# Macaron block: tree-routed feed-forward layers around causal latent attention with rotary embedding

A Trainium2 kernel in Tile, and a series of changes to it. Each change is traced through the code, then its result is given.

`ffn` routes each token through a binary tree, scatters token rows into DRAM buffers grouped by leaf block, runs the leaf matmuls group by group, and gathers the results by slot index. `attention` walks 16 units (four batches, four head groups) of 12 steps each: `largest` takes score maxima, `guard` folds them into the queries, `weights` follows ten steps later, and `weigh` one step after that. `prepare`, `level` and `finish` are generators resumed between those steps. Attention splits PSUM into six `big` and two `sm` tiles, which is all eight banks that the Trainium skill's page "PSUM — Partial Sum Buffer" lists per partition. The framework derives the waits from tile accesses in code order, and a tile takes one of its tag's slots at its first write.

## The inputs

The reference program's inputs, by name, type and shape:

~~~text
L0_attn_x: float32 [4, 1024, 256]
L0_attn_wq: float32 [256, 256]
L0_attn_w_down: float32 [256, 128]
L0_attn_wk_up: float32 [128, 256]
L0_attn_wv_up: float32 [128, 256]
L0_attn_wo: float32 [256, 256]
L0_ffn_q_nw: float32 [255, 256]
L0_ffn_q_nb: float32 [255]
L0_ffn_q_w1: float32 [256, 256, 16]
L0_ffn_q_b1: float32 [256, 16]
L0_ffn_q_w2: float32 [256, 16, 256]
L0_ffn_q_b2: float32 [256, 256]
L0_ffn_k_nw: float32 [255, 256]
L0_ffn_k_nb: float32 [255]
L0_ffn_k_w1: float32 [256, 256, 16]
L0_ffn_k_b1: float32 [256, 16]
L0_ffn_k_w2: float32 [256, 16, 256]
L0_ffn_k_b2: float32 [256, 256]
L0_ffn_v_nw: float32 [255, 256]
L0_ffn_v_nb: float32 [255]
L0_ffn_v_w1: float32 [256, 256, 16]
L0_ffn_v_b1: float32 [256, 16]
L0_ffn_v_w2: float32 [256, 16, 256]
L0_ffn_v_b2: float32 [256, 256]
L0_ffn_f_nw: float32 [255, 256]
L0_ffn_f_nb: float32 [255]
L0_ffn_f_w1: float32 [256, 256, 16]
L0_ffn_f_b1: float32 [256, 16]
L0_ffn_f_w2: float32 [256, 16, 256]
L0_ffn_f_b2: float32 [256, 256]
~~~

## The kernel

This version passes the check below. Parts that the changes do not touch are left out, as marked.

~~~python
import math
from contextlib import ExitStack, contextmanager
from itertools import chain, islice
import numpy as np
import concourse.bacc as bacc
import concourse.bass as bass
import concourse.tile as tile
from concourse import mybir
from concourse._compat import with_exitstack
from concourse.bass_utils import run_bass_kernel_spmd
from concourse.bass_types import dram_disjoint_views
from concourse.masks import make_identity, make_upper_triangular
F32 = mybir.dt.float32
BF16 = mybir.dt.bfloat16
I32 = mybir.dt.int32
AF = mybir.ActivationFunctionType
ALU = mybir.AluOpType
AX = mybir.AxisListType
PSUM = bass.MemoryType.PSUM
DRAM = bass.MemoryType.DRAM
P = 128
B, T, E = 4, 1024, 256
NTOK = B * T
NT = NTOK // P
TPB = T // P
KC = E // P
DEPTH = 8
NODES = 2**DEPTH - 1
LEAVES = 2**DEPTH
LW = 16
EPB = P // LW
NBLK = LEAVES // EPB
BLK_LEVEL = 5
NGRP = (NTOK - NBLK) // P + NBLK
GCOL = 64
NSLOT = NGRP * P
FFFS = ("q", "k", "v", "f")
XW = E + 1
GT = 4
GTOK = GT * P
H = 16
HD = E // H
HPAD = 32
LAT = E // 2
PAGE = 64
NEG = -1.0e30
C_JC, C_G, C_B, C_N2, C_EID, C_PID = 0, 32, 96, 128, 256, 257
C_COLS = 258
def bc(ap, axis, n):
    v = ap.unsqueeze(axis)
    shape = list(v.shape)
    shape[axis] = n
    return v.to_broadcast(shape)
@with_exitstack
def macaron_kernel(ctx: ExitStack, tc: tile.TileContext, a: dict, out: bass.AP):
    nc = tc.nc
    const = ctx.enter_context(tc.tile_pool(name="const", bufs=1))
    resid = ctx.enter_context(tc.tile_pool(name="resid", bufs=1))
    dram = ctx.enter_context(tc.tile_pool(name="dram", bufs=1, space=DRAM))
    psum = {}
    @contextmanager
    def banks(pairs, singles, few=0):
        with ExitStack() as es:
            for key, bufs in (("two", pairs), ("big", singles), ("sm", few)):
                if bufs:
                    psum[key] = es.enter_context(
                        tc.tile_pool(name=f"p{key}", bufs=bufs, space=PSUM, reuse_waits="tile")
                    )
            if not few:
                psum["sm"] = psum["big"]
            yield
    n_psum = [0]
    def bank(key, shape):
        n_psum[0] += 1
        tag = "big" if psum[key] is psum["big"] else key
        return psum[key].tile(shape, F32, tag=tag, name=f"{key}{n_psum[0]}")
    def two(shape):
        return bank("two", shape)
    def big(shape):
        return bank("big", shape)
    def sm(shape):
        return bank("sm", shape)
    xres = resid.tile([P, NT, E], F32, name="xres")
    moments = [resid.tile([P, NT, 2], F32, name=f"moments{i}") for i in range(2)]
    xn = None
    ident = const.tile([P, P], F32, name="ident")
    make_identity(nc, ident)
    tri = const.tile([P, P], BF16, name="tri")
    make_upper_triangular(nc, tri, 1.0, diag=False)
    ones = const.tile([P, P], BF16, name="ones")
    nc.gpsimd.memset(ones, 1.0)
    cst = const.tile([P, C_COLS], F32, name="cst")
    nc.sync.dma_start(cst, a["cst"])
    pid = cst[:, C_PID : C_PID + 1]
    eid = const.tile([P, P], F32, name="eid")
    for e in range(EPB):
        nc.vector.memset(eid[:, e * LW : (e + 1) * LW], float(e))
    nwT = const.tile([P, KC, len(FFFS), 2 * P], F32, name="nwT")
    thr = const.tile([P, len(FFFS), 2], F32, name="thr")
    anc = const.tile([P, 2, LEAVES], BF16, name="anc")
    oneb = const.tile([P, 2], F32, name="oneb")
    leafs = const.tile([P, 2, NBLK + 2], BF16, name="leafs")
    mod32 = const.tile([P, 1], F32, name="mod32")
    with tc.tile_pool(name="nodes", bufs=2) as np_, banks(0, 8):
        nc.vector.memset(nwT[:, :, :, NODES:], 0.0)
        nc.vector.memset(thr, 0.0)
        for f, nm in enumerate(FFFS):
            pt = [sm([P, 2 * P]) for _ in range(KC)]
            for r in range(2):
                n = min(P, NODES - r * P)
                nw = np_.tile([P, E], F32, name="nw", bufs=8)
                nc.sync.dma_start(nw[:n], a[f"{nm}_nw"][r * P : r * P + n, :])
                nc.scalar.dma_start(
                    thr[:n, f, r : r + 1], a[f"{nm}_nb"][r * P : r * P + n].unsqueeze(1)
                )
                for c in range(KC):
                    nc.tensor.transpose(
                        pt[c][:, r * P : r * P + n], nw[:n, c * P : (c + 1) * P], ident[:n, :n]
                    )
            for c in range(KC):
                nc.vector.tensor_copy(nwT[:, c, f, :NODES], pt[c][:, :NODES])
        nc.vector.tensor_scalar_mul(thr, thr, -1.0)
        row = np_.tile([P, LEAVES], F32, name="row", bufs=1)
        nc.vector.tensor_scalar_mul(row[:, :P], cst[:, C_N2 : C_N2 + P], 0.5)
        nc.vector.tensor_scalar_add(row[:, P:], row[:, :P], float(P))
        num = np_.tile([P, 2], F32, name="num", bufs=1)
# ... lines 127 to 129 left out
        t1 = np_.tile([P, 1], F32, name="t1", bufs=1)
# ... lines 131 to 134 left out
        for r in range(2):
            wid = np_.tile([P, 1], F32, name="wid")
            lvl = np_.tile([P, 1], F32, name="lvl")
# ... lines 138 to 145 left out
            lo = np_.tile([P, 1], F32, name="lo")
            nc.vector.tensor_scalar_add(lo, num[:, r : r + 1], 1.0)
            nc.vector.tensor_sub(lo, lo, lvl)
            nc.vector.tensor_mul(lo, lo, wid)
            part = np_.tile([P, LEAVES], F32, name="part")
            sign = np_.tile([P, LEAVES], F32, name="sign")
            nc.vector.tensor_scalar(sign, row, lo, -1.0, ALU.is_ge, ALU.mult)
            for k, by in ((0.5, 2.0), (0.5, -1.0)):
                nc.vector.tensor_scalar(t1, wid, k, None, ALU.mult)
                nc.vector.tensor_add(lo, lo, t1)
                nc.vector.tensor_scalar(part, row, lo, by, ALU.is_ge, ALU.mult)
                nc.vector.tensor_add(sign, sign, part)
            nc.vector.tensor_copy(anc[:, r, :], sign)
        keep = np_.tile([P, 1], F32, name="keep", bufs=1)
        nc.vector.tensor_scalar(keep, pid, float(P - 1), None, ALU.is_lt)
        nc.vector.tensor_scalar(anc[:, 1, :], anc[:, 1, :], keep, None, ALU.mult)
        for r in range(2):
            pb = sm([P, 1])
# ... lines 164 to 170 left out
            by = np_.tile([P, NBLK + 1], F32, name="by")
# ... lines 172 to 174 left out
            nc.vector.tensor_sub(leafs[:, r, :NBLK], by[:, :NBLK], by[:, 1:])
            nc.vector.tensor_copy(leafs[:, r, NBLK : NBLK + 1], num[:, r : r + 1])
            blk = np_.tile([P, 1], F32, name="blk")
            nc.vector.tensor_reduce(blk, by, AX.X, ALU.add)
            nc.vector.tensor_scalar(blk, blk, -float(EPB), float(EPB), ALU.mult, ALU.add)
            nc.vector.tensor_add(leafs[:, r, NBLK + 1 :], blk, num[:, r : r + 1])
    xs, osrt = [], []
    for nm in FFFS[:3]:
        xs.append(dram.tile([NSLOT, XW], F32, name=f"xs_{nm}"))
        osrt.append(dram.tile([NSLOT, E], F32, name=f"os_{nm}"))
    xs.append(xs[0])
    osrt.append(osrt[0])
    zero = const.tile([P, XW], F32, name="zero")
    nc.vector.memset(zero, 0.0)
    def rows_moments(pool, dst, src):
        st = pool.tile([P, 6], F32, name="bn_st", tag="bn_st")
        nc.vector.bn_stats(st, src)
        nc.vector.bn_aggr(dst, st)
    def both_norms(pool, var, n):
        r = pool.tile([P, n], F32, name="ln_r", tag="ln_r")
        nc.vector.tensor_scalar_add(r, var, 1e-5)
        nc.scalar.activation(r, r, AF.Sqrt)
        nc.vector.reciprocal(r, r)
        s = pool.tile([P, n], F32, name="sd_r", tag="sd_r")
# ... lines 199 to 205 left out
    def transposed(pool, src, nm, bufs=None):
        pt = sm([P, KC, P])
        for c in range(KC):
            nc.tensor.transpose(pt[:, c, :], src[:, c * P : (c + 1) * P], ident)
        dst = pool.tile([P, KC, P], F32, name=nm, tag=nm, bufs=bufs)
        nc.scalar.copy(dst, pt)
        return dst
    def x_of(t):
        return xn[:, t, 1 : 1 + E]
    def row_of(f, t):
        lo = 1 - f % 2
        return xn[:, t, lo : lo + XW]
    def leaf_col(f):
        return 0 if f % 2 else E + 1
    def route(pool, f, t, oh, acc, leaf):
        xT = pool.tile([P, KC, GTOK], F32, name="xT", tag="xT")
        for i in range(0, GT, 2):
            pt = sm([P, KC, 2 * P])
            for k in range(2):
                for c in range(KC):
                    nc.tensor.transpose(
                        pt[:, c, k * P : (k + 1) * P], x_of(t + i + k)[:, c * P : (c + 1) * P], ident
                    )
            nc.scalar.copy(xT[:, :, i * P : (i + 2) * P], pt)
        yield
        bits = pool.tile([P, 2, GTOK], BF16, name="bits", tag="bits")
        for r in range(2):
            pl = sm([P, GTOK])
            for c in range(KC):
# ... lines 235 to 240 left out
                )
            nc.vector.tensor_scalar(bits[:, r, :], pl, thr[:, f, r : r + 1], None, ALU.is_gt)
        yield
        hot = pool.tile([P, 2, GTOK], BF16, name="hot", tag="hot")
# ... lines 245 to 272 left out
    def routes(pool, f, oh, acc, leaf, before):
        n = NT // GT
        live = {}
        before(0)
        for k in range(n + 3):
            for j in (k - 1, k - 3, k, k - 2):
                if 0 <= j < n:
                    if j == k:
                        live[k] = route(pool, f, k * GT, oh, acc, leaf)
                    next(live[j], None)
            if k + 1 < n:
                before(k + 1)
    def place(pool, oh, acc, slot, gblk, sel):
        pc = sm([P, NBLK])
        nc.tensor.matmul(pc, ones, acc[:, NT], start=True, stop=True)
        cnt = pool.tile([P, NBLK], F32, name="cnt", tag="cnt")
        nc.vector.tensor_copy(cnt, pc)
        m1 = pool.tile([P, NBLK, NT], BF16, name="m1", tag="m1")
        nc.vector.tensor_tensor(
            m1, bc(cnt, 2, NT), bc(cst[:, C_JC : C_JC + NT], 1, NBLK), ALU.is_gt
        )
        ng = pool.tile([P, NBLK], F32, name="ng", tag="ng")
        nc.vector.tensor_reduce(ng, m1, AX.X, ALU.add)
        gend = pool.tile([P, NBLK], F32, name="gend", tag="gend")
        onesf = cst[:, C_B + 1 : C_B + 2].to_broadcast([P, NBLK])
        nc.vector.tensor_tensor_scan(gend, onesf, ng, 0.0, ALU.mult, ALU.add)
        first = pool.tile([P, NBLK], F32, name="first", tag="first")
        nc.vector.tensor_sub(first, gend, ng)
        nc.vector.tensor_scalar_mul(first, first, float(P))
        for h in range(2):
            ts_ = slice(h * NT // 2, (h + 1) * NT // 2)
# ... lines 304 to 306 left out
            row = pool.tile([P, NT // 2, NBLK], F32, name="row", tag="row")
            nc.vector.tensor_tensor(row, pr, bc(first, 1, NT // 2), ALU.add)
            nc.vector.tensor_tensor(row, row, oh[:, ts_, :], ALU.mult)
            sf = pool.tile([P, NT // 2], F32, name="sf", tag="sf", bufs=2)
            nc.vector.tensor_reduce(sf, row, AX.X, ALU.add)
            nc.vector.tensor_copy(slot[h], sf)
        gb = pool.tile([P, GCOL], F32, name="gb", tag="gb")
        for h in range(2):
            gs = slice(h * GCOL // 2, (h + 1) * GCOL // 2)
            m2 = pool.tile([P, GCOL // 2, NBLK], BF16, name="m2", tag="m1")
            nc.vector.tensor_tensor(
                m2, bc(cst[:, C_G : C_G + GCOL][:, gs], 2, NBLK), bc(gend, 1, GCOL // 2), ALU.is_ge
            )
            nc.vector.tensor_reduce(gb[:, gs], m2, AX.X, ALU.add)
        nc.vector.tensor_scalar_min(gb, gb, float(NBLK - 1))
        nc.vector.tensor_copy(gblk, gb[:1, :])
        nc.vector.tensor_scalar(sel, gb[: 3 * NBLK, :], mod32[: 3 * NBLK], None, ALU.is_equal)
    def slot_of(slot, t):
        h, i = divmod(t, NT // 2)
        return slot[h][:, i : i + 1]
    def scatter(f, slot):
        views = dram_disjoint_views(xs[f], NT)
        for t in range(NT):
            nc.gpsimd.indirect_dma_start(
                out=views[t],
                out_offset=bass.IndirectOffsetOnAxis(ap=slot_of(slot, t), axis=0),
                in_=row_of(f, t),
                in_offset=None,
            )
    def load_second(pool, f):
        w2 = pool.tile([P, NBLK, E], F32, name=f"w2_{FFFS[f]}", tag="w2")
        nc.sync.dma_start(w2, a[f"{FFFS[f]}_w2"].rearrange("(b e) l d -> (e l) b d", e=EPB))
        return w2
    def load_first(pool, f, w1, b1p):
        nm = FFFS[f]
        b1 = pool.tile([3 * NBLK, P], F32, name=f"b1_{nm}", tag="b1")
        for k in range(3):
            nc.sync.dma_start(
                b1[k * NBLK : (k + 1) * NBLK, :],
                a[f"{nm}_b1"].rearrange("(b e) l -> b (e l)", e=EPB),
            )
        nc.vector.tensor_copy(b1p, b1)
# ... lines 349 to 355 left out
        def load(hf, c):
            raw = pool.tile([P, P, LW], F32, name=f"raw_{nm}{hf}{c}", tag="raw", bufs=2)
            nc.sync.dma_start(raw, a[f"{nm}_w1"][hf * P : (hf + 1) * P, c * P : (c + 1) * P])
            return raw
        raws = [load(*p) for p in part[:2]]
        yield
        for k, (hf, c) in enumerate(part):
            raw = raws.pop(0)
            dst = w1[:, c, hf * nb_half : (hf + 1) * nb_half, :].rearrange(
                "p b (e l) -> p l b e", l=LW
            )
            for l0 in range(0, LW, 4):
                pw = sm([P, 4, P])
                for l in range(4):
                    nc.tensor.transpose(pw[:, l, :], raw[:, :, l0 + l], ident)
                src = pw.rearrange("p l (b e) -> p l b e", e=EPB)
                if l0 % 8:
                    nc.vector.tensor_copy(dst[:, l0 : l0 + 4], src)
                else:
                    nc.scalar.copy(dst[:, l0 : l0 + 4], src)
                if l0 + 4 == LW and k + 2 < len(part):
                    raws.append(load(*part[k + 2]))
                yield
    PRE = 4
    REGS = 16
    def leaves(pool, f, w1, w2, b1p, sel, gblk, func):
        x0, lf = (1, 0) if f % 2 else (0, E)
        blk = {}
        def load(g):
            xg = pool.tile([P, XW], F32, name="xg", tag="xg", bufs=PRE + 2)
            nc.sync.dma_start(xg, xs[f][g * P : (g + 1) * P, :])
            return xg
        def turn(xg):
            pa = sm([P, KC, P])
            for c in range(KC):
                nc.tensor.transpose(pa[:, c, :], xg[:, x0 + c * P : x0 + (c + 1) * P], ident)
            xT = pool.tile([P, KC, P], F32, name="xgT", tag="xgT", bufs=3)
            nc.vector.tensor_copy(xT, pa)
            return xT
        def hidden(g, xg, xT):
            if g % REGS == 0:
                n = min(REGS, NGRP - g)
                _, vals = nc.values_load_multi_w_load_instructions(
                    gblk[:, g : g + n],
# ... lines 400 to 413 left out
            hm = pool.tile([P, P], F32, name="hm", tag="hm", bufs=3)
# ... lines 415 to 418 left out
        def active(hm):
            pt = sm([P, P])
            nc.tensor.transpose(pt, hm, ident)
            hid = pool.tile([P, P], F32, name="hid", tag="hid", bufs=3)
            nc.scalar.activation(hid, pt, func)
            return hid
        def result(g, hid):
            po = sm([P, E])
            nc.tensor.matmul(po, hid, w2[:, bass.ds(blk.pop(g), 1), :], start=True, stop=True)
            og = pool.tile([P, E], F32, name="og", tag="og", bufs=4)
            nc.scalar.copy(og, po)
            nc.sync.dma_start(osrt[f][g * P : (g + 1) * P, :], og)
        rows, turned, hms, hids = {}, {}, {}, {}
        for g in range(-PRE, NGRP + 4):
            if g + PRE < NGRP:
                rows[g + PRE] = load(g + PRE)
            if 0 <= g - 4:
                result(g - 4, hids.pop(g - 4))
            if 0 <= g - 1 < NGRP:
                hms[g - 1] = hidden(g - 1, rows.pop(g - 1), turned.pop(g - 1))
            if 0 <= g < NGRP:
                turned[g] = turn(rows[g])
# ... lines 441 to 444 left out
    def fetch(pool, f, t, slot, bufs=3):
        y = pool.tile([P, E], F32, name=f"y_{FFFS[f]}", tag=f"y_{FFFS[f]}", bufs=bufs)
        nc.gpsimd.indirect_dma_start(
            out=y,
            out_offset=None,
            in_=osrt[f],
            in_offset=bass.IndirectOffsetOnAxis(ap=slot_of(slot, t), axis=0),
        )
        return y
    def fetch_b2(pool, f, t, leaf, bufs=3):
        b2 = pool.tile([P, E], F32, name=f"b2_{FFFS[f]}", tag=f"b2_{FFFS[f]}", bufs=bufs)
        nc.gpsimd.indirect_dma_start(
            out=b2,
            out_offset=None,
            in_=a[f"{FFFS[f]}_b2"],
            in_offset=bass.IndirectOffsetOnAxis(ap=leaf[:, t : t + 1], axis=0),
        )
        return b2
    def score(pool, qT, kT, i):
# ... lines 464 to 473 left out
        mx = pool.tile([P, 1], F32, name="mx", tag="mx")
        nc.vector.tensor_reduce(mx, ps, AX.X, ALU.max)
        nc.vector.tensor_scalar_mul(mx, mx, -1.0 / math.sqrt(E))
        pr = pool.tile([P, T], F32, name="pr", tag="pr")
        rs = pool.tile([P, 1], F32, name="rs", tag="rs")
# ... lines 479 to 481 left out
    def weigh(pool, vb, t, pr, rs):
        pT = pool.tile([P, TPB, P], F32, name="pT", tag="pT")
# ... lines 484 to 494 left out
    def ffn(first: bool, last: bool):
        nonlocal xn
        def drain(*gens):
            for g in gens:
                for _ in g:
                    pass
        def stage(es, name, bufs, side="left"):
            return es.enter_context(
                tc.tile_pool(name=name, bufs=bufs, side=side, reuse_waits="tile")
            )
        with ExitStack() as es:
            xn = stage(es, "xnp", 1).tile([P, NT, E + 2], F32, name="xn")
            idx = stage(es, "idx", 1)
            slot, leaf, gblk, sel, b1p = [], [], [], [], []
            for nm in FFFS:
                slot.append(
                    [idx.tile([P, NT // 2], I32, name=f"slot_{nm}{h}") for h in range(2)]
                )
                leaf.append(idx.tile([P, NT], I32, name=f"leaf_{nm}"))
                gblk.append(idx.tile([1, GCOL], I32, name=f"gblk_{nm}"))
                sel.append(idx.tile([3 * NBLK, GCOL], BF16, name=f"sel_{nm}"))
                b1p.append(idx.tile([3 * NBLK, P], BF16, name=f"b1p_{nm}"))
            def hots_of(pool, f, bufs):
                nm = FFFS[f]
                oh = pool.tile([P, NT, NBLK], BF16, name=f"oh_{nm}", tag="oh", bufs=bufs)
                acc = pool.tile([P, NT + 1, NBLK], BF16, name=f"acc_{nm}", tag="acc", bufs=bufs)
                nc.vector.memset(acc[:, 0], 0.0)
                return oh, acc
            qs = ExitStack()
            with ExitStack() as ws, banks(0, 8):
                wp, raw, lp = stage(ws, "w", 1), stage(ws, "raw", 1), stage(ws, "leaves", 2)
                def w1_of(f):
                    return wp.tile([P, KC, NBLK, P], F32, name=f"w1_{FFFS[f]}", tag="w1")
                with ExitStack() as hs:
                    hp, pp = stage(hs, "head", 2), stage(hs, "place", 1)
                    scale = None
                    if first:
                        mom = hp.tile([P, NT, 2], F32, name="mom", bufs=1)
# ... lines 533 to 592 left out
                qT0 = head.tile([P, KC, T], F32, name="qT0")
                kT0 = head.tile([P, KC, T], F32, name="kT0")
                def turned(pool, f, t, dst, bufs=3):
                    y, b2 = fetch(pool, f, t, slot[f], bufs), fetch_b2(pool, f, t, leaf[f], bufs)
                    yield
                    nc.vector.tensor_add(y, y, b2)
                    pt = sm([P, KC, P])
                    for c in range(KC):
                        nc.tensor.transpose(pt[:, c, :], y[:, c * P : (c + 1) * P], ident)
                    nc.scalar.copy(dst, pt)
                def first_batch():
                    for f, dst in ((1, kT0), (0, qT0)):
                        for i in range(TPB):
                            yield turned(early, f, i, dst[:, :, i * P : (i + 1) * P], 2)
# ... lines 607 to 616 left out
            with qs, ExitStack() as ats, banks(2, 4):
                ap = stage(ats, "attn", 2)
                ready = {}
                def values(b):
                    vb = ap.tile([P, TPB, E], F32, name="vb", tag="vb")
                    for i in range(TPB):
                        t = b * TPB + i
                        y, b2 = fetch(ap, 2, t, slot[2]), fetch_b2(ap, 2, t, leaf[2])
                        nc.vector.tensor_add(vb[:, i, :], y, b2)
                    return vb
                def gather(b):
                    qT = ap.tile([P, KC, T], F32, name="qT", tag="qT")
                    kT = ap.tile([P, KC, T], F32, name="kT", tag="kT")
                    vb = ap.tile([P, TPB, E], F32, name="vb", tag="vb")
                    ready[b] = qT, kT, vb
                    for i in range(TPB):
                        t = b * TPB + i
                        for f, dst in ((0, qT), (1, kT)):
                            drain(turned(ap, f, t, dst[:, :, i * P : (i + 1) * P]))
                        y, b2 = fetch(ap, 2, t, slot[2]), fetch_b2(ap, 2, t, leaf[2])
                        nc.vector.tensor_add(vb[:, i, :], y, b2)
                        yield
# ... lines 639 to 659 left out
            with ExitStack() as fs, banks(0, 8):
                wp, raw = stage(fs, "w_f", 1), stage(fs, "raw_f", 1)
                pp, lp, ep = stage(fs, "place_f", 1), stage(fs, "leaves_f", 2), stage(fs, "end", 2)
                w1 = wp.tile([P, KC, NBLK, P], F32, name="w1_f", tag="w1")
                build = load_first(raw, 3, w1, b1p[3])
                next(build)
                w2 = load_second(wp, 3)
                place(pp, *hot_f, slot[3], gblk[3], sel[3])
                scatter(3, slot[3])
                drain(build)
                def settle():
                    for t in range(NT):
                        b2 = fetch_b2(ep, 3, t, leaf[3], bufs=4)
                        yield
                        for add in (x_of(t), b2):
                            nc.vector.scalar_tensor_tensor(
                                xres[:, t, :], add, 0.5, xres[:, t, :], ALU.mult, ALU.add
                            )
                        yield
                settling = settle()
                for _ in leaves(lp, 3, w1, w2, b1p[3], sel[3], gblk[3], AF.Gelu):
                    next(settling, None)
                drain(settling)
                for t in range(NT):
# ... lines 684 to 687 left out
                    if last:
                        nc.sync.dma_start(
                            out[t // TPB, (t % TPB) * P : (t % TPB + 1) * P, :], xres[:, t, :]
                        )
                    else:
                        rows_moments(ep, moments[0][:, t, :], xres[:, t, :])
    def attention():
        QB = 4
        QN = QB * P
        MROW, PROW = HD, HD + 1
        with ExitStack() as es:
            es.enter_context(banks(0, 6, 2))
            wp = es.enter_context(tc.tile_pool(name="aw", bufs=1, reuse_waits="tile"))
            ap = es.enter_context(tc.tile_pool(name="mla", bufs=2, reuse_waits="tile"))
            wq = wp.tile([P, KC, E], F32, name="wq_sb")
            nc.sync.dma_start(wq, a["wq"].rearrange("(c p) n -> p c n", p=P))
            wd = wp.tile([P, KC, LAT], F32, name="wd_sb")
            nc.sync.dma_start(wd, a["w_down"].rearrange("(c p) n -> p c n", p=P))
            wkv = wp.tile([P, 2, E], F32, name="wkv_sb")
            nc.sync.dma_start(wkv[:, 0, :], a["wk_up"])
            nc.sync.dma_start(wkv[:, 1, :], a["wv_up"])
            wo = wp.tile([P, KC, E], F32, name="wo_sb")
            nc.sync.dma_start(wo, a["wo"].rearrange("(c p) n -> p c n", p=P))
            rope = wp.tile([P, TPB, 2, HD], F32, name="rope_sb")
            nc.sync.dma_start(rope, a["rope"])
            kpad = wp.tile([P, H, HPAD], F32, name="kpad")
            qpad = wp.tile([P, H, HPAD], F32, name="qpad")
            mpads = [wp.tile([P, QB, 4, HPAD], F32, name=f"mpad{n}") for n in range(2)]
# ... lines 716 to 718 left out
            qhide = wp.tile([P, TPB, TPB], F32, name="qhide")
            khide = wp.tile([P, TPB, TPB], F32, name="khide")
# ... lines 721 to 726 left out
            for n in range(2):
                v = wp.tile([P, TPB, H, HPAD], F32, name=f"vpad{n}")
                nc.gpsimd.memset(v, 0.0)
                nc.gpsimd.memset(v[:, :, :, HD : HD + 1], 1.0)
                vpads.append(v)
            def rotate(dst, src, i):
                s2 = src.rearrange("p h (w s) -> p h w s", s=2)
                tmp = ap.tile([P, H, HD], F32, name="rtmp", tag="rtmp", bufs=1)
                t2 = tmp.rearrange("p h (w s) -> p h w s", s=2)
                sn = rope[:, i, 1, :].rearrange("p (w s) -> p w s", s=2)
                nc.vector.tensor_tensor(dst[:, :, :HD], src, bc(rope[:, i, 0, :], 1, H), ALU.mult)
                for s in range(2):
                    nc.vector.tensor_tensor(
                        t2[:, :, :, s], s2[:, :, :, 1 - s], bc(sn[:, :, s], 1, H), ALU.mult
                    )
                nc.gpsimd.tensor_add(dst[:, :, :HD], dst[:, :, :HD], tmp)
                hide = qhide if dst is qpad else khide
                nc.gpsimd.tensor_copy(dst[:, :, PROW : PROW + TPB], bc(hide[:, i, :], 1, H))
            def heads_out(src):
                pt = sm([P, H // 4, P])
                for hg in range(H // 4):
                    nc.tensor.transpose(
                        pt[:, hg, :],
                        src[:, 4 * hg : 4 * hg + 4, :].rearrange("p h d -> p (h d)"),
                        ident,
                    )
                return pt
            mv = moments[0]
            rstd = wp.tile([P, NT], F32, name="rstd")
# ... lines 756 to 759 left out
            def prepare(b, i):
                v, t = vpads[b % 2], b * TPB + i
                if i == 0:
                    qTs[b] = ap.tile([P, H // 4, T], F32, name="qTh", tag="qTh")
                    kTs[b] = ap.tile([P, H // 4, T], F32, name="kTh", tag="kTh")
                z = ap.tile([P, E], F32, name="z", tag="z")
                nc.vector.tensor_scalar(
                    z, xres[:, t, :], mv[:, t, 0:1], rstd[:, t : t + 1], ALU.subtract, ALU.mult
                )
                zT = transposed(ap, z, "zT")
                yield
                pl = sm([LAT, P])
                for c in range(KC):
                    nc.tensor.matmul(
                        pl, wd[:, c, :], zT[:, c, :], start=(c == 0), stop=(c == KC - 1)
                    )
                lat = ap.tile([LAT, P], F32, name="lat", tag="lat")
                nc.scalar.copy(lat, pl)
                yield
                pq = sm([P, H, HD])
                for c in range(KC):
                    nc.tensor.matmul(
                        pq, zT[:, c, :], wq[:, c, :], start=(c == 0), stop=(c == KC - 1)
                    )
                rotate(qpad, pq, i)
                yield
                pk = sm([P, 2, H, HD])
                nc.tensor.matmul(pk, lat, wkv, start=True, stop=True)
                rotate(kpad, pk[:, 0], i)
                nc.scalar.copy(v[:, i, :, :HD], pk[:, 1])
                yield
                nc.scalar.copy(qTs[b][:, :, i * P : (i + 1) * P], heads_out(qpad))
                yield
                nc.scalar.copy(kTs[b][:, :, i * P : (i + 1) * P], heads_out(kpad))
            mxs, outs = {}, {}
            def maxima(b, hg):
                if (b, hg) not in mxs:
                    mxs[b, hg] = ap.tile([P, TPB, 2, 4], F32, name="mxh", tag="mxh")
                return mxs[b, hg]
            def largest(b, hg, i, c, pair):
                qT, kT = qTs[b], kTs[b]
                n0 = 512 * c
                n = min(512, (i + 1) * P - n0)
                for u in range(2 * pair, 2 * pair + 2):
                    r = HPAD * u
                    ps = big([P, 512])
                    nc.tensor.matmul(
                        ps[:, :n],
                        qT[r : r + HPAD, hg, i * P : (i + 1) * P],
                        kT[r : r + HPAD, hg, n0 : n0 + n],
                        start=True,
                        stop=True,
                    )
                    nc.vector.tensor_reduce(
                        maxima(b, hg)[:, i, c, u : u + 1], ps[:, :n], AX.X, ALU.max
                    )
            def guard(b, hg, qb):
                mx = maxima(b, hg)[:, qb * QB : (qb + 1) * QB]
                if qb:
                    nc.vector.tensor_max(mx[:, :, 0], mx[:, :, 0], mx[:, :, 1])
                nc.gpsimd.tensor_scalar_mul(mpads[qb][:, :, :, MROW], mx[:, :, 0], -1.0)
                yield
                pt = sm([P, QB, P])
                for n in range(QB):
                    nc.tensor.transpose(
                        pt[:, n, :], mpads[qb][:, n].rearrange("p h d -> p (h d)"), ident
                    )
                q = qTs[b][:, hg, qb * QN : (qb + 1) * QN]
                nc.vector.tensor_tensor(q, pt.rearrange("p n t -> p (n t)"), q, ALU.add)
            def weights(b, hg, qb, j, pair):
                qT, kT = qTs[b], kTs[b]
                off = max(0, (j - QB * qb) * P)
                pT = ap.tile([P, 2, QN], F32, name="pTh", tag="pTh", bufs=5)
                for u in range(2):
                    r = HPAD * (2 * pair + u)
                    ps = big([P, 512])
                    nc.tensor.matmul(
                        ps[:, off:],
                        kT[r : r + HPAD, hg, j * P : (j + 1) * P],
                        qT[r : r + HPAD, hg, qb * QN + off : (qb + 1) * QN],
                        start=True,
                        stop=True,
                    )
                    nc.scalar.activation(
                        pT[:, u, off:], ps[:, off:], AF.Exp, scale=1.0 / math.sqrt(HD)
                    )
                return pT
            def weigh(b, hg, qb, j, pTs, acc):
                off = max(0, (j - QB * qb) * P)
                for pair in range(2):
                    for u in range(2):
                        r = HPAD * (2 * pair + u)
                        nc.tensor.matmul(
                            acc[r : r + HPAD, off:],
                            vpads[b % 2][:, j, 4 * hg + 2 * pair + u, :],
                            pTs[pair][:, u, off:],
                            start=(j == 0),
                            stop=(j == QB * qb + QB - 1),
                        )
            def level(b, hg, qb, acc):
                ou = ap.tile([P, QN], F32, name="ou", tag="ou")
                nc.scalar.copy(ou, acc)
                yield
                if b not in outs:
                    outs[b] = ap.tile([P, TPB, H, HD], F32, name="o", tag="o")
                pt = sm([P, QB, 4, HPAD])
                for n in range(QB):
                    nc.tensor.transpose(
                        pt[:, n].rearrange("p h d -> p (h d)"), ou[:, n * P : (n + 1) * P], ident
                    )
                rs = ap.tile([P, QB, 4], F32, name="rsh", tag="rsh")
                nc.vector.reciprocal(rs, pt[:, :, :, HD])
                nc.vector.tensor_tensor(
                    outs[b][:, qb * QB : (qb + 1) * QB, 4 * hg : 4 * hg + 4, :],
                    pt[:, :, :, :HD],
                    bc(rs, 3, HD),
                    ALU.mult,
                )
            def finish(b, i):
                oT = transposed(ap, outs[b][:, i].rearrange("p h d -> p (h d)"), "oT")
                yield
                px = sm([P, E])
                for c in range(KC):
                    nc.tensor.matmul(
                        px, oT[:, c, :], wo[:, c, :], start=(c == 0), stop=(c == KC - 1)
                    )
                t = b * TPB + i
                nc.vector.tensor_add(xres[:, t, :], px, xres[:, t, :])
                rows_moments(ap, moments[1][:, t, :], xres[:, t, :])
            UNIT, LAG = 12, 10
# ... lines 890 to 892 left out
            ]
            by_tile = [(i, c) for i in range(TPB) for c in range(1 + i // QB)]
            units = [(b, hg) for b in range(B) for hg in range(H // 4)]
            ways = [(qb, j) for qb in range(TPB // QB) for j in range(QB * (qb + 1))]
            def in_turn(gens, wide):
                live = []
                gens = iter(gens)
                while True:
                    while len(live) < wide:
                        g = next(gens, None)
                        if g is None:
                            break
                        live.append(g)
                    if not live:
                        return
                    g = live.pop(0)
                    if next(g, g) is not g:
                        live.append(g)
                    yield
            urgent, ways_out = [], []
            acc, behind = None, None
            prep = iter(())
            for n in range(len(units) * UNIT + LAG):
                first = n < UNIT
                if n % (4 * UNIT) == LAG + 1 and n // (4 * UNIT) + 1 < B:
                    b = n // (4 * UNIT) + 1
                    prep = chain(*[prepare(b, i) for i in range(TPB)])
                s = w = None
                if n < len(units) * UNIT:
                    s = (*units[n // UNIT], *(by_tile if first else by_width)[n % UNIT])
                    if first and s[3] == 0:
                        for _ in prepare(0, s[2]):
                            pass
                if n >= LAG:
                    m = n - LAG
                    w = (*units[m // UNIT], *ways[m % UNIT])
                pTs = [None, None]
                for wave in range(2):
                    if w:
                        pTs[1 - wave] = weights(*w, 1 - wave)
                    if s:
                        largest(*s, wave)
                    if wave == 0:
                        if behind:
                            (b, hg, qb, j), pTb = behind
                            if j == 0:
                                acc = sm([P, QN])
                            weigh(b, hg, qb, j, pTb, acc)
                            if j == QB * qb + QB - 1:
                                urgent.append(level(b, hg, qb, acc))
                                next(urgent[-1])
                                if qb and hg == H // 4 - 1:
                                    ways_out.append(
                                        in_turn([finish(b, i) for i in range(TPB)], 2)
                                    )
                        next(prep, None)
                        if n % 3 == 0:
                            next(prep, None)
                    elif urgent:
                        next(urgent.pop(0), None)
                    elif ways_out and next(ways_out[0], ways_out) is ways_out:
                        ways_out.pop(0)
                behind = (w, pTs) if w else None
                if s:
                    at = (7, 11) if not first else (3, 11)
                    for qb in range(2):
                        if n % UNIT == at[qb]:
                            g = guard(*s[:2], qb)
                            next(g)
                            urgent.insert(0, g)
                if n % (4 * UNIT) == 4 * UNIT - 1:
                    for _ in prep:
                        pass
            (b, hg, qb, j), pTb = behind
            weigh(b, hg, qb, j, pTb, acc)
            ways_out.append(in_turn([finish(b, i) for i in range(TPB)], 3))
            for g in [*urgent, level(b, hg, qb, acc), *ways_out]:
                for _ in g:
                    pass
    ffn(first=True, last=False)
    attention()
    ffn(first=False, last=True)
def _constants():
    p = np.arange(P, dtype=np.float32)[:, None]
    cst = np.zeros((P, C_COLS), np.float32)
    cst[:, C_JC : C_JC + NT] = np.arange(NT) * P
# ... lines 979 to 989 left out
_NAMES = {f"L0_attn_{n}": n for n in ("x", "wq", "w_down", "wk_up", "wv_up", "wo")}
_NAMES |= {
    f"L0_ffn_{f}_{n}": f"{f}_{n}" for f in FFFS for n in ("nw", "nb", "w1", "b1", "w2", "b2")
}
def kernel(**inputs):
# ... lines 995 to 997 left out
    aps = {
        n: nc.dram_tensor(f"in_{n}", v.shape, mybir.dt.from_np(v.dtype), kind="ExternalInput").ap()
        for n, v in arrays.items()
    }
    out = nc.dram_tensor("out_0", (B, T, E), F32, kind="ExternalOutput").ap()
# ... lines 1003 to 1007 left out
~~~

## The check

Each version is built for the chip and then run in the instruction-level simulator with its race detector on. The run must end, and the outputs must be finite and agree with the reference within bounds. A version can fail by a data race (a PSUM bank conflict among them), a semaphore race, a deadlock, NaN or inf, wrong values, a read of memory that it has not written, or a refusal by the build. The simulator fills memory that was never written with NaN and refuses most reads of bytes that still belong to an earlier tile. Tile gives a tile its slot at its first write; tiles of one tag take their slots in the order in which the code first writes them, while other ready work may be reordered; a deadlock over slots is found when the kernel is built.

## Change 1, to the kernel above

~~~diff
--- before.py
+++ after.py
@@ -911,7 +911,7 @@
                     yield
             urgent, ways_out = [], []
             acc, behind = None, None
-            prep = iter(())
+            prep, made = chain(*[prepare(0, i) for i in range(TPB)]), 0
             for n in range(len(units) * UNIT + LAG):
                 first = n < UNIT
                 if n % (4 * UNIT) == LAG + 1 and n // (4 * UNIT) + 1 < B:
@@ -920,9 +920,8 @@
                 s = w = None
                 if n < len(units) * UNIT:
                     s = (*units[n // UNIT], *(by_tile if first else by_width)[n % UNIT])
-                    if first and s[3] == 0:
-                        for _ in prepare(0, s[2]):
-                            pass
+                    if first:
+                        made += sum(1 for _ in islice(prep, max(0, 5 * s[2] + 6 - made)))
                 if n >= LAG:
                     m = n - LAG
                     w = (*units[m // UNIT], *ways[m % UNIT])
@@ -932,6 +931,8 @@
                         pTs[1 - wave] = weights(*w, 1 - wave)
                     if s:
                         largest(*s, wave)
+                    if first:
+                        made += sum(1 for _ in islice(prep, 3 if s[2] < QB else 2))
                     if wave == 0:
                         if behind:
                             (b, hg, qb, j), pTb = behind
@@ -945,8 +946,9 @@
                                     ways_out.append(
                                         in_turn([finish(b, i) for i in range(TPB)], 2)
                                     )
-                        next(prep, None)
-                        if n % 3 == 0:
+                        if not first:
+                            next(prep, None)
+                        if n % 3 == 0 and not first:
                             next(prep, None)
                     elif urgent:
                         next(urgent.pop(0), None)
~~~

The batch 0 `prepare` generators are chained into `prep` and advanced in counted steps, up to `5 * s[2] + 6` before each step's scores and two or three more per wave. Two things are to be checked: whether `5 * s[2] + 6` resumptions include the `kTs` write of tile `s[2]` before `largest` reads it, and whether batch 0's chain is exhausted when `prep` is rebound at `LAG + 1`.

`prepare` has five `yield`s and writes `kTs[b]` after the fifth. In the chain, tile i owns yields 5i+1 to 5i+5, and the resumption that delivers yield 5i+6 first runs tile i's `kTs` copy. `by_tile` gives `s[2]` the values 0, 1, 2, 3, 4, 4, 5, 5, 6, 6, 7, 7. The catch-up at n = 0 takes 6 and each wave 3, so `made` is 12, 18, 24 and 30 after n = 0 to 3, against 11, 16, 21 and 26 needed at n = 1 to 4. `largest` reads queries of tile `i` and keys below `(i + 1) * P`, all written earlier in the code.

Two per wave bring `made` to 34 and 38 after n = 4 and 5. At n = 6, wave 0 takes the last two of 40 yields; wave 1 asks again, runs tile 7's `kTs` copy and ends the chain. The rebinding comes at n = 11. The catch-up there takes 41 - 40 = 1 step of batch 1 and the waves four; batch 1 has `vpads[1]` and the second slots of `qTh` and `kTh`, so batch 0's operands stay intact.

Verdict: it passes the check.

Result: the version passed the check.

## Change 2, on top of change 1

~~~diff
--- before.py
+++ after.py
@@ -931,8 +931,6 @@
                         pTs[1 - wave] = weights(*w, 1 - wave)
                     if s:
                         largest(*s, wave)
-                    if first:
-                        made += sum(1 for _ in islice(prep, 3 if s[2] < QB else 2))
                     if wave == 0:
                         if behind:
                             (b, hg, qb, j), pTb = behind
~~~

The per-wave `islice` of `prep` is removed, so during the first unit batch 0 is prepared only by the counted catch-up at the top of each step. Two things are to be checked: whether that catch-up alone writes all of `qTs[0]` and `kTs[0]` that each `largest` reads, and whether it finishes batch 0's last tile before `prep` is rebound to batch 1.

The catch-up asks for `5 * s[2] + 6 - made` resumptions before either wave of a step. A tile of `prepare` yields five times and copies into `kTs[b]` after its fifth yield, so yield 5i+6, which is tile i+1's first, is reached only through tile i's last copy. `made` becomes 6, 11, 16, 21 and 26 at n = 0 to 4, 31 at n = 6 and 36 at n = 8; the steps n = 5, 7 and 9, with `s[3]` equal to 1, take nothing. At each step tiles 0 to `s[2]` are complete, and `largest` reads queries of tile `s[2]` and keys no further than `(i + 1) * P`.

At n = 10, `s[2]` is 7 and the catch-up asks for 41 - 36 = 5. It receives yields 37 to 40; the fifth request runs tile 7's `kTs` copy and ends the chain with `made` at 40. Only at n = 11 is `prep` rebound. The same line then takes one step of batch 1, which computes `z` and `zT` alone. Later steps call `next(prep, None)`, which finishes batch 1 before n = 48 reads it.

Verdict: it passes the check.

Result: the version passed the check.

## Change 3, to the kernel above

~~~diff
--- before.py
+++ after.py
@@ -1,6 +1,6 @@
 import math
 from contextlib import ExitStack, contextmanager
-from itertools import chain, islice
+from itertools import islice
 import numpy as np
 import concourse.bacc as bacc
 import concourse.bass as bass
@@ -916,7 +916,7 @@
                 first = n < UNIT
                 if n % (4 * UNIT) == LAG + 1 and n // (4 * UNIT) + 1 < B:
                     b = n // (4 * UNIT) + 1
-                    prep = chain(*[prepare(b, i) for i in range(TPB)])
+                    prep = in_turn([prepare(b, i) for i in range(TPB)], 2)
                 s = w = None
                 if n < len(units) * UNIT:
                     s = (*units[n // UNIT], *(by_tile if first else by_width)[n % UNIT])
@@ -950,8 +950,8 @@
                             next(prep, None)
                     elif urgent:
                         next(urgent.pop(0), None)
-                    elif ways_out and next(ways_out[0], ways_out) is ways_out:
-                        ways_out.pop(0)
+                    elif ways_out:
+                        next(ways_out[0], None)
                 behind = (w, pTs) if w else None
                 if s:
                     at = (7, 11) if not first else (3, 11)
~~~

Later batches are prepared two tiles at a time through `in_turn`, and an exhausted entry of `ways_out` is no longer popped. Two things are to be checked: whether `qpad` and `kpad` still hold a tile's own values when `heads_out` transposes them, and whether every `finish` reading an `outs` tile is issued before a later batch's first write needs that tile's slot.

`in_turn` with `wide` 2 resumes tiles i and i+1, for even i, alternately. Tile i's `rotate(qpad, pq, i)` is followed by tile i+1's, and tile i calls `heads_out(qpad)` only at its own second resumption after its rotate. There is one `qpad` and one `kpad`, so tile i's columns receive tile i+1's values. That fault shows as wrong values when the kernel runs; the second place already stops the build.

`finish` yields once, so a batch's `in_turn` ends on its seventeenth call. Batch 0's is appended at n = 58, is used up during batch 1, and frees `outs[0]`. It then stays `ways_out[0]`, so the generators of batches 1 and 2 are not called inside the loop. Tag `o` has two slots, and `outs[1]` and `outs[2]` hold both when `level` first writes `outs[3]` at n = 158.

That multiply waits with its `pt` in one `sm` slot. The `level` of n = 166 also writes `outs[3]` and keeps its `pt` in the other. The `acc` of n = 167 gets no slot, so `weigh` stops and `pTh` and `big` fill. The `finish` reads that free `o` need `sm` tiles ordered behind that `acc`: the circle closes.

Verdict: it deadlocks.

Result: the version deadlocked.

~~~text
DeadlockException: Deadlock detected!
Tile o_18548 (needed by I-18556, InstTensorTensor from kernel.py::872) is waiting for a slot of tag 'o' (without tag= or offset=, a tile's tag is its name) of pool 'mla' (bufs=2); all of that tag's slots are held by o_14635, o_16652.
Tile sm3098_18828 (needed by I-18829, InstMatmult from kernel.py::852) is waiting for a slot of tag 'sm' of pool 'psm' (bufs=2); all of that tag's slots are held by sm3026_18549, sm3093_18807.
Tile pTh_18866 (needed by I-18869, InstActivation from kernel.py::843) is waiting for a slot of tag 'pTh' (without tag= or offset=, a tile's tag is its name) of pool 'mla' (bufs=5); all of that tag's slots are held by pTh_18775, pTh_18794, pTh_18815, pTh_18833, pTh_18848.
[cut]
~~~

## Change 4, on top of change 1

~~~diff
--- before.py
+++ after.py
@@ -946,9 +946,8 @@
                                     ways_out.append(
                                         in_turn([finish(b, i) for i in range(TPB)], 2)
                                     )
-                        if not first:
-                            next(prep, None)
-                        if n % 3 == 0 and not first:
+                        next(prep, None)
+                        if n % 3 == 0:
                             next(prep, None)
                     elif urgent:
                         next(urgent.pop(0), None)
~~~

The wave 0 calls of `next(prep, None)` run during the first unit too, where they advance `prep` without adding to `made`. Two things are to be checked: whether each tile of batch 0 is fully prepared before `largest` reads it with `made` counted this way, and whether what the catch-up takes from batch 1's `prep` at `LAG + 1` leaves intact the buffers batch 0 still reads.

The two `next(prep, None)` calls advance the chain without raising `made`, so the true number of yields taken is never below `made`. Tile i is complete once yield 5i+6 is requested, and the catch-up brings `made` to `5 * s[2] + 6` or meets the chain's end. After n = 0 to 3, `made` is 12, 18, 24 and 30, while the true count is 14, 21, 28 and 36. At n = 4, wave 0 reaches yield 39; wave 1 takes yield 40 and asks again, which runs tile 7's `kTs` copy. Batch 0 is whole with `made` at 33, and every later `largest` reads written columns.

The exhausted chain gives the catch-ups of n = 8 to 10 nothing, so `made` is still 33 when `prep` is rebound at n = 11. The catch-up then takes 41 - 33 = 8 yields of batch 1, and the waves five more. These write `qTs[1]`, `kTs[1]` and `vpads[1]`. `mla` has `bufs=2`, so batch 0's `qTh` and `kTh` keep their own slots, and `vpads[0]` is another tile. `qpad` and `kpad` are free, because batch 0's last `heads_out` was issued at n = 4.

Verdict: it passes the check.

Result: the version passed the check.
